# A change to a kernel

A Trainium2 kernel in raw Bass. Each change is traced through the code before it is run; then its result is given, and at the end why.

## The inputs

From the reference program:

~~~python
kernel_name = 'mk_seq_postln_d1_jaxref_r4_5f6fe2'
~~~

The reference program's inputs, by name, type and shape:

~~~text
L0_attn_x: float32 [2, 2048, 256]
L0_attn_Wq: float32 [256, 1024]
L0_attn_Wk: float32 [256, 1024]
L0_attn_Wv: float32 [256, 1024]
L0_attn_Wproj: float32 [1024, 256]
L0_attn_q_rms_w: float32 [64]
L0_attn_k_rms_w: float32 [64]
L0_attn_omega: float32 [16]
L0_attn_u: float32 [16, 64]
L0_ffn_w1_w: float32 [1024, 256]
L0_ffn_w1_s: float32 [1024]
L0_ffn_w2_w: float32 [1024, 256]
L0_ffn_w2_s: float32 [1024]
L0_ffn_h1_w: float32 [1024, 1024]
L0_ffn_h1_s: float32 [1024]
L0_ffn_h2_w: float32 [1024, 1024]
L0_ffn_h2_s: float32 [1024]
L0_ffn_w3_w: float32 [256, 1024]
L0_ffn_w3_s: float32 [256]
~~~

## The kernel

This version passes the check below. Parts that the changes do not touch are left out, as marked.

~~~python
import concourse.bass as bass
from concourse import mybir
from contextlib import ExitStack
F32 = mybir.dt.float32
F32R = mybir.dt.float32r
ACT = mybir.ActivationFunctionType
ALU = mybir.AluOpType
AX = mybir.AxisListType
B, T, C = 2, 2048, 256
H, D = 16, 64
HID = 1024
P = 128
TT = T // P
KC = C // P
QB = 512
NQB = T // QB
# ... lines 17 to 23 left out
UNITS = [(qb, kt) for qb in range(NQB) for kt in range(TQ * (qb + 1))]
# ... lines 25 to 30 left out
NTR = 2 * NQB + NQB
NYM = 3
NXT = TT // 2
PAIRS = H // 2
OUTS = NQB * NYM
# ... lines 36 to 41 stand in the diff
    return sum(1 for qt, _ in MAXES if qt // TQ <= qb)
def segment_steps(main, turned, projected, more, odd, new_x):
    extra = []
    if turned:
        extra += [(0.0, ("values in",)), (0.0, ("bias",))]
        extra += [(0.01 + 0.03 * i, ("turn", i)) for i in range(2 * NQB)]
        last_turn = 0.01 + 0.03 * (2 * NQB - 1)
# ... lines 49 to 55 left out
    if new_x:
        extra += [(0.005 + 0.028 * j, ("new x", j)) for j in range(NXT)]
# ... lines 58 to 62 left out
    if more:
        extra += [(0.60, ("weights",))]
    if main and not odd:
        extra += [(0.12, ("output weights",))]
# ... lines 67 to 91 left out
    assert not outs
    return steps
def attention(nc, x, wq, wk, wv, wproj, q_rms_w, k_rms_w, omega, u, sum_dram):
    ctx = ExitStack()
    with ctx:
# ... lines 97 to 102 left out
        ident = sb("ident", [P, P])
# ... lines 104 to 108 left out
        xt_hi = sb("xt_hi", [P, KC, T], F32R)
        xt_lo = sb("xt_lo", [P, KC, T], F32R)
        w_in = sb("w_in", [P, KC, WCOLS])
        w_hi = sb("w_hi", [P, KC, WCOLS], F32R)
        w_lo = sb("w_lo", [P, KC, WCOLS], F32R)
        wg_tmp = sb("wg_tmp", [P, KC, D])
# ... lines 115 to 124 left out
        bias = [sb(f"bias{i}", [P, TT, NQB]) for i in range(2)]
        away = sb("away", [P, TT, NQB])
# ... lines 127 to 141 left out
        maxes = sb("maxes", [P, TT, NQB])
# ... lines 143 to 149 left out
        one = sb("one", [P, KC])
# ... lines 151 to 154 left out
        ps_v = pb("ps_v")
        ps_p = pb("ps_p")
        ps_t = pb("ps_t")
        ps_y = pb("ps_y")
        s_par = sem("s_par")
        s_cg = sem("s_cg")
        s_cv = sem("s_cv")
        s_ce = sem("s_ce")
        s_pw = sem("s_pw")
        s_const = sem("s_const")
# ... lines 165 to 171 left out
        w_done = sem("w_done")
        wp_load = sem("wp_load")
        wp_done = sem("wp_done")
# ... lines 175 to 187 left out
        dup = [[sem(f"dup{i}{qb}") for qb in range(NQB)] for i in range(2)]
# ... lines 189 to 192 left out
        ex_done = sem("ex_done")
        pv_done = sem("pv_done")
        rc_done = sem("rc_done")
        y_done = sem("y_done")
        ym_full = sem("ym_full")
# ... lines 198 to 203 stand in the diff
                self.w, self.h_w, self.slot, self.other = w, h_w, slot, 1 - slot
                self.pair, self.hp, self.ym, self.yt, self.ym_last, self.new_x = pair, hp, ym, yt, ym_last, new_x
                self.batch = batch
                self.steps = segment_steps(main is not None, turned is not None, projected is not None,
                                           w is not None, slot == 1, new_x)
            def attended(self, ahead):
                return (self.turned, self.other, self.pair + self.slot) if ahead else (self.main, self.slot, self.pair)
        def over_heads(eng, begin, segment, end):
# ... lines 212 to 214 left out
            def pair_of(first, hp, batch):
                g = 2 * (first + hp)
                ym = NXT * (batch + 1) + OUTS * (first + hp)
                yt = NXT * (batch + 1) + NQB * (first + hp)
                h = 2 * hp
                segment(Segment(g, g + 1, g + 2, h + 2, g + 3, h + 3, 0, first + hp, hp, ym, yt, ym, batch=batch))
                return g, h, ym, yt
            for batch in range(B):
                first = batch * PAIRS
                with eng.Fori(0, PAIRS - 2) as hp:
                    g, h, ym, yt = pair_of(first, hp, batch)
                    segment(Segment(g + 1, g + 2, g + 3, h + 3, g + 4, h + 4, 1, first + hp, hp, ym, yt, ym, batch=batch))
                hp = PAIRS - 2
                g, h, ym, yt = pair_of(first, hp, batch)
                more = batch + 1 < B
                segment(Segment(g + 1, g + 2, g + 3, h + 3, g + 4 if more else None, 0, 1, first + hp, hp, ym, yt, ym, batch=batch))
                hp = PAIRS - 1
                g, ym, yt = g + 2, ym + OUTS, yt + NQB
                if more:
                    segment(Segment(g, g + 1, g + 2, 0, g + 3, 1, 0, first + hp, hp, ym + NXT, yt + NXT, ym, new_x=True, batch=batch))
                    segment(Segment(g + 1, g + 2, g + 3, 1, g + 4, 2, 1, first + hp, hp, ym + NXT, yt + NXT, ym, batch=batch))
                else:
                    segment(Segment(g, g + 1, None, 0, None, 0, 0, first + hp, hp, ym, yt, ym, batch=batch))
                    segment(Segment(g + 1, None, None, 0, None, 0, 1, first + hp, hp, ym, yt, ym, batch=batch))
                end(batch)
        block = ctx.enter_context(nc.Block())
        @block.sync
        def _(sp):
# ... lines 243 to 245 left out
            def load_weights(n, h):
                sp.wait_ge(w_done, 1 + 2 * n)
# ... lines 248 to 250 left out
            def load_x_rows(batch, ym, j):
                if j >= 2:
                    sp.wait_ge(ym_full, 1 + ym + j - 1)
                row = batch * T + 2 * j * P
                sp.dma_start(x_rows[j % 2][:], x[row:row + 2 * P, :].rearrange("(t p) c -> p t c", p=P)).then_inc(xr_in[j % 2], 16)
            def load_acc(batch):
                sp.dma_start(acc[:], x[batch * T:(batch + 1) * T, :].rearrange("(t p) c -> p t c", p=P)).then_inc(x_in, 16)
            def begin():
                load_weights(0, 0)
                for j in range(NXT):
                    load_x_rows(0, 0, j)
                load_acc(0)
            def segment(sg):
                if sg.main is not None and sg.slot == 0:
# ... lines 265 to 271 stand in the diff
                        n, s = sg.turned, sg.other
                        cols = slice(qc * QB, (qc + 1) * QB)
                        sp.wait_ge(qk_hi, 1 + 2 * NQB * n + 2 * qc + 1)
                        sp.dma_start(k_split[s][0:D, cols].bitcast(F32), k_ext[s][0:D, cols].bitcast(F32)).then_inc(dup[s][qc], 16)
# ... lines 276 to 284 stand in the diff
                for qb in range(NQB):
                    sp.wait_ge(ym_free, 1 + NXT * B + OUTS * PAIRS * (batch + 1) - NYM * (NQB - 1 - qb))
                    sp.dma_start(sum_dram[batch * T + qb * QB:batch * T + (qb + 1) * QB, :].rearrange("(t p) c -> p t c", p=P),
                                 acc[:, qb * TQ:(qb + 1) * TQ, :]).then_inc(sum_out, 16)
                sp.wait_ge(sum_out, 16 * NQB * (batch + 1))
                if batch + 1 < B:
                    load_acc(batch + 1)
            over_heads(sp, begin, segment, end)
        @block.gpsimd
        def _(gp):
            made = [0]
            def link(ins):
# ... lines 297 to 303 stand in the diff
            link(nc.gpsimd.memset(y_tok[:], 0.0))
            link(nc.gpsimd.memset(power[:], -0.5))
            link(nc.gpsimd.memset(half[:], 0.5))
            link(nc.gpsimd.memset(one[:], 1.0))
            for i in range(2):
                link(nc.gpsimd.memset(values[i][:, :, D:D + 1], 1.0))
            link(nc.gpsimd.memset(w_in[:, :, CG:CG + 1], 0.0))
# ... lines 311 to 318 stand in the diff
                                        base=0, pattern=[[-1, P]], channel_multiplier=1))
            link(nc.gpsimd.memset(k_tok[:, :, R_SHIFT:R_SHIFT + 1], 1.0))
            for r in range(2):
                link(nc.gpsimd.iota(q_tok[:, :, R_BIAS + r:R_BIAS + r + 1], pattern=[[-P, TT], [0, 1]], base=0,
                                   channel_multiplier=-1, allow_small_or_imprecise_dtypes=True))
            link(nc.gpsimd.memset(q_tok[:, :, R_BIAS + 2:R_BIAS + 4], 1.0))
            link(nc.gpsimd.iota(key_no[:], pattern=[[P, TT]], base=0, channel_multiplier=1,
                               allow_small_or_imprecise_dtypes=True))
            link(nc.gpsimd.iota(away[:], pattern=[[P, TT], [-QB, NQB]], base=0, channel_multiplier=1,
                               allow_small_or_imprecise_dtypes=True))
            ytok_rows = y_tok[:].rearrange("p t c -> p (t c)")
            link(nc.gpsimd.iota(ytok_rows[D:D + 2, :], pattern=[[0, NQB], [-1, QB]], base=0, channel_multiplier=0,
                               allow_small_or_imprecise_dtypes=True))
# ... lines 332 to 339 stand in the diff
                gp.wait_ge(pj_full, 1 + NPJ * n)
                nc.gpsimd.tensor_tensor(w_hi[:], w_in[:], one[:].unsqueeze(2).broadcast_to([P, KC, WCOLS]), ALU.mult).then_inc(w_done, 1)
                gp.wait_ge(w_done, 1 + 2 * n + 1)
                nc.gpsimd.tensor_tensor(w_lo[:], w_in[:], w_hi[:].bitcast(F32), ALU.subtract).then_inc(w_done, 1)
            def begin():
                split_weights(0)
            def segment(sg):
                for step in sg.steps:
                    if step[0] == "weights":
                        split_weights(sg.w)
                    if step[0] == "values in":
                        n = sg.turned
                        gp.wait_ge(pj_free, 1 + NPJ * (n + 1))
                        gp.wait_ge(pv_done, BEFORE + NU * (n - 1))
                        nc.gpsimd.tensor_tensor(values[sg.other][:, :, 0:D], raw[:, :, CV:CV + D],
                                                one[:, 0:1].unsqueeze(2).broadcast_to([P, TT, D]), ALU.mult).then_inc(v_in, 1)
                    if step[0] == "square":
                        n = sg.projected
                        gp.wait_ge(pj_free, 1 + NPJ * (n + 1))
                        if sg.turned is not None:
                            gp.wait_ge(tr_free, 1 + NTR * sg.turned + 2 * NQB)
                        nc.gpsimd.tensor_tensor(k_tok[:, :, 0:D], raw[:, :, CK:CK + D], raw[:, :, CK:CK + D], ALU.mult)
                        nc.gpsimd.tensor_tensor(q_tok[:, :, 0:D], raw[:, :, CQ:CQ + D], raw[:, :, CQ:CQ + D], ALU.mult).then_inc(sq_done, 1)
                    if step[0] == "power":
                        n = sg.projected
                        gp.wait_ge(ms_done, n + 2)
# ... lines 366 to 368 left out
                    if step[0] == "output weights":
                        gp.wait_ge(wp_load, 16 * (sg.pair + 1))
                        gp.wait_ge(ym_full, 1 + sg.ym_last)
                        nc.gpsimd.tensor_tensor(wp_hi[:], wp_in[:], one[:, 0:1].broadcast_to([P, C]), ALU.mult).then_inc(wp_done, 1)
                        gp.wait_ge(wp_done, 1 + 2 * sg.pair + 1)
                        nc.gpsimd.tensor_tensor(wp_lo[:], wp_in[:], wp_hi[:].bitcast(F32), ALU.subtract).then_inc(wp_done, 1)
            over_heads(gp, begin, segment, lambda batch: None)
# ... lines 376 to 394 stand in the diff
                        u_ = step[1]
                        n, slot, _ = sg.attended(step[2])
                        qb, kt = UNITS[u_]
                        off = max(0, kt - TQ * qb) * P
                        act.wait_ge(st_full, NU * n + u_ + 1)
                        act.wait_ge(pv_done, BEFORE + NU * n + u_ + 1 - PR)
                        nc.scalar.activation(exps[:, u_ % PR, off:QB], ps_s[u_ % 2][:, off:QB], ACT.Exp,
                                             bias=bias[slot][:, kt, qb:qb + 1]).then_inc(ex_done, 1)
                    if step[0] == "new x":
                        turn_x(step[1], sg.ym - NXT)
                    if step[0] == "project":
# ... lines 406 to 410 left out
                        nc.scalar.activation(raw[:, 2 * j:2 * j + 2, 0:ONE],
                                             ps_p[:, 0:2 * WCOLS].rearrange("p (t c) -> p t c", t=2)[:, :, 0:ONE],
                                             ACT.Copy).then_inc(pj_free, 1)
                    if step[0] == "gate exp":
                        act.wait_ge(gate, 1 + GATE * sg.projected + 2)
                        nc.scalar.activation(g[:, 1, :], g[:, 0, :], ACT.Exp).then_inc(gate_e, 1)
                    if step[0] == "turn":
                        m, i = sg.turned, step[1]
                        cols = slice((i // 2) * QB, (i // 2 + 1) * QB)
                        dst = (k_ext, q_max)[i % 2][sg.other]
                        act.wait_ge(tr_full, 1 + NTR * m + i + 1)
                        nc.scalar.activation(dst[:, cols], ps_t[:], ACT.Copy).then_inc(qk_hi, 1)
                    if step[0] == "out" and step[2] == 0:
                        qb = step[1]
                        act.wait_ge(ym_full, 1 + sg.ym + NYM * qb + 1)
                        nc.scalar.activation(yt_hi[:], ps_y[:], ACT.Copy).then_inc(yt_done, 1)
            over_heads(act, begin, segment, lambda batch: None)
        @block.vector
        def _(dve):
            def softplus(link, x_ap, out_ap, part):
# ... lines 431 to 439 left out
                for k in {2: (13,), 3: (11, 9), 4: (7, 5), 5: (3,)}.get(part, ()):
                    link(nc.vector.scalar_tensor_tensor(p, p, 1.0 / k, z, ALU.add, ALU.mult))
                if part == 5:
                    link(nc.vector.scalar_tensor_tensor(p, p, 1.0, s, ALU.add, ALU.mult))
# ... lines 444 to 449 stand in the diff
                ins.then_inc(s_cv, 1)
                dve.wait_ge(s_cv, count[0])
            dve.wait_ge(s_par, 64)
            dve.wait_ge(s_cg, GP_CONSTANTS)
# ... lines 454 to 457 left out
            dve.wait_ge(s_ce, 1)
# ... lines 459 to 468 left out
            nc.vector.tensor_copy(ident_r[:], ident[:])
# ... lines 470 to 475 left out
            nc.vector.memset(mean_sq[:], 1.0).then_inc(s_const, 1)
            dve.sem_inc(wg_done, 1)
            dve.sem_inc(ms_done, 1)
            dve.sem_inc(gate, 1)
            dve.sem_inc(tr_free, 1)
# ... lines 481 to 494 stand in the diff
                nc.vector.tensor_tensor(wg_tmp[:], w_in[:, :, CK:CK + D],
                                        u_gate[:, bass.ds(h, 1), :].broadcast_to([P, KC, D]), ALU.mult).then_inc(wg_t, 1)
                dve.wait_ge(wg_t, n + 1)
# ... lines 498 to 505 stand in the diff
                gcount = [0]
                def glink(ins):
                    gcount[0] += 1
                    ins.then_inc(gate, 1)
                    dve.wait_ge(gate, 1 + GATE * sg.projected + gcount[0])
                for step in sg.steps:
                    if step[0] == "weights":
                        gate_weights(sg.w, sg.h_w)
                    if step[0] == "new x":
                        turn_x(step[1], sg.yt - NXT)
                    if step[0] == "bias":
                        dve.wait_ge(gate, 1 + GATE * (m + 1))
                        dve.wait_ge(ex_done, BEFORE + NU * (m - 1))
                        nc.vector.tensor_tensor(bias[s][:], away[:], k_tok[:, :, R_BIAS:R_BIAS + 1].broadcast_to([P, TT, NQB]),
# ... lines 520 to 547 left out
                    if step == ("gate c", SOFTPLUS_PARTS + 1):
                        nc.vector.tensor_copy(c_hi[:], c)
                        glink(nc.vector.tensor_copy(jc_hi[:], jc))
                        nc.vector.tensor_tensor(k_tok[:, :, R_BIAS + 1], c, c_hi[:].bitcast(F32), ALU.subtract)
                        glink(nc.vector.tensor_tensor(k_tok[:, :, R_BIAS + 3], jc, jc_hi[:].bitcast(F32), ALU.subtract))
                        assert gcount[0] == GATE
                    if step[0] == "turn":
                        i = step[1]
                        cols = slice((i // 2) * QB, (i // 2 + 1) * QB)
                        dve.wait_ge(qk_hi, 1 + 2 * NQB * m + i + 1)
                        dst, hi = ((k_split[s][D:P, cols], k_ext[s]), (q_ext[s][0:D, cols], q_max[s]))[i % 2]
                        nc.vector.tensor_tensor(dst, ps_t[0:D, :], hi[0:D, cols].bitcast(F32), ALU.subtract).then_inc(tr_free, 1)
                    if step[0] == "max":
# ... lines 561 to 564 left out
                        if v == 0:
                            dve.wait_ge(nm_done, 1 + NQB * m)
# ... lines 567 to 572 left out
                    if step[0] == "shift":
                        qb = step[1]
                        dve.wait_ge(tr_full, 1 + NTR * m + 2 * NQB + qb + 1)
                        nc.vector.tensor_copy(q_ext[s][R_SHIFT:R_SHIFT + 1, qb * QB:(qb + 1) * QB],
                                              ps_t[R_SHIFT:R_SHIFT + 1, :]).then_inc(tr_free, 1)
                    if step[0] == "divide":
                        qb = step[1]
                        pv = ps_v[:, 0:TQ * (D + 1)].rearrange("p (t c) -> p t c", t=TQ)
                        dve.wait_ge(pv_done, BEFORE + NU * n + len([1 for q, _ in UNITS if q <= qb]))
                        dve.wait_ge(y_done, 1 + NQB * n + qb)
                        nc.vector.reciprocal(recip[:], pv[:, :, D]).then_inc(rc_done, 1)
                        dve.wait_ge(rc_done, NQB * n + qb + 1)
                        nc.vector.tensor_tensor(y_tok[:, qb * TQ:(qb + 1) * TQ, second * D:(second + 1) * D],
                                                pv[:, :, 0:D], recip[:].unsqueeze(2).broadcast_to([P, TQ, D]), ALU.mult).then_inc(y_done, 1)
                    if step[0] == "out":
                        qb, i = step[1], step[2]
                        if i == 0:
                            dve.wait_ge(yt_done, sg.yt + qb + 1)
                            nc.vector.tensor_tensor(yt_lo[:], ps_y[:], yt_hi[:].bitcast(F32), ALU.subtract).then_inc(ym_free, 1)
                        else:
                            t0 = qb * TQ + 2 * (i - 1)
                            if qb == 0 and i == 1:
                                dve.wait_ge(x_in, 16 * (sg.batch + 1))
                            dve.wait_ge(ym_full, 1 + sg.ym + NYM * qb + i + 1)
                            nc.vector.tensor_tensor(acc[:, t0:t0 + 2, :], acc[:, t0:t0 + 2, :],
                                                    ps_y[:].rearrange("p (t c) -> p t c", t=2), ALU.add).then_inc(ym_free, 1)
# ... lines 599 to 620 stand in the diff
                    last = nc.tensor.matmul(out, a, c, start=i == 0, stop=i == len(terms) - 1)
                return last
            def segment(sg):
                m, s = sg.turned, sg.other
                for step in sg.steps:
                    if step[0] == "new x":
                        turn_x(step[1], sg.ym - NXT, 1)
                    if step[0] == "scores":
# ... lines 629 to 633 left out
                        if kt == 0:
                            pe.wait_ge(tr_free, 1 + NTR * n + 2 * NQB + qb + 1)
# ... lines 636 to 641 left out
                        q = slice(qb * QB + off, (qb + 1) * QB)
                        k = slice(kt * P, (kt + 1) * P)
# ... lines 644 to 648 left out
                    if step[0] == "values":
# ... lines 650 to 653 left out
                        if kt == 0:
                            pe.wait_ge(y_done, 1 + NQB * n + qb)
                        for t in range(max(0, kt - TQ * qb), TQ):
                            last = nc.tensor.matmul(ps_v[:, t * (D + 1):(t + 1) * (D + 1)],
# ... lines 658 to 662 left out
                    if step[0] == "project":
                        j, p = step[1], sg.projected
                        if j == 0:
                            pe.wait_ge(w_done, 1 + 2 * (p + 1))
                            pe.wait_ge(ym_free, 1 + NXT)
                            if sg.new_x:
                                pe.wait_ge(ym_free, 1 + sg.ym)
                        pe.wait_ge(pj_free, 1 + NPJ * p + j)
                        for t in range(2):
                            tok = slice((2 * j + t) * P, (2 * j + t + 1) * P)
                            last = split_product(ps_p[:, t * WCOLS:(t + 1) * WCOLS],
                                                 [((xt_hi[:, k, tok], xt_lo[:, k, tok]), (w_hi[:, k, :], w_lo[:, k, :]))
                                                  for k in range(KC)])
                        last.then_inc(pj_full, 1)
                    if step[0] == "turn":
# ... lines 678 to 682 left out
                        for t in range(TQ):
                            last = nc.tensor.transpose(ps_t[:, t * P:(t + 1) * P], src[:, (i // 2) * TQ + t, :], ident[:])
                        last.then_inc(tr_full, 1)
                    if step[0] == "max":
                        v = step[1]
                        qt, kc = MAXES[v]
                        if kc == 0 and qt % TQ == 0:
                            pe.wait_ge(qk_hi, 1 + 2 * NQB * m + 2 * (qt // TQ) + 2)
# ... lines 691 to 698 left out
                    if step[0] == "shift":
                        qb = step[1]
                        pe.wait_ge(nm_done, 1 + NQB * m + qb + 1)
                        pe.wait_ge(tr_free, 1 + NTR * m + 2 * NQB + qb)
# ... lines 703 to 707 left out
                    if step[0] == "out":
                        qb, i = step[1], step[2]
                        pe.wait_ge(ym_free, 1 + sg.ym + NYM * qb + i)
                        if i == 0:
                            pe.wait_ge(y_done, 1 + NQB * sg.main + qb + 1)
                            for t in range(TQ):
                                last = nc.tensor.transpose(ps_y[:, t * P:(t + 1) * P], y_tok[:, qb * TQ + t, :], ident[:])
                        else:
                            if qb == 0:
                                pe.wait_ge(wp_done, 1 + 2 * (sg.pair + 1))
                            for t in range(2):
                                tok = slice((2 * (i - 1) + t) * P, (2 * (i - 1) + t + 1) * P)
                                last = split_product(ps_y[:, t * C:(t + 1) * C], [((yt_hi[:, tok], yt_lo[:, tok]), (wp_hi[:], wp_lo[:]))])
                        last.then_inc(ym_full, 1)
            over_heads(pe, begin, segment, lambda batch: None)
NTOK = 512
NBLK = B * T // NTOK
OC = HID // P
# ... lines 726 to 731 left out
        last = nc.tensor.matmul(out, a, c, start=i == 0, stop=i == len(terms) - 1)
    return last
def stage_target(item, half, table):
    hi, lo, row, narrow = table[item]
    if narrow:
        cut = slice((row + 2 * half) * P, (row + 2 * half + 2) * P)
        return [w[:, :, cut].rearrange("p k (o c) -> p o k c", o=2) for w in (hi, lo)]
    return [w[:, 4 * half:4 * half + 4, row * P:(row + 1) * P] for w in (hi, lo)]
def ffn_up(nc, sum_dram, x1_dram, w1_w, w1_s, w2_w, w2_s, h1_w, h1_s, a_dram):
    ctx = ExitStack()
    with ctx:
# ... lines 743 to 748 left out
        ident = sb("up_ident", [P, P])
        stage = [sb(f"up_stage{i}", [P, 8 * P]) for i in range(STAGES)]
        w1_hi, w1_lo = sb("w1_hi", [P, KC, HID], F32R), sb("w1_lo", [P, KC, HID], F32R)
        w2_hi, w2_lo = sb("w2_hi", [P, KC, HID], F32R), sb("w2_lo", [P, KC, HID], F32R)
# ... lines 753 to 759 left out
        x_hi, x_lo = sb("x_hi", [P, KC, NTOK], F32R), sb("x_lo", [P, KC, NTOK], F32R)
# ... lines 761 to 768 left out
        par = sem("up_par")
        made = sem("up_made")
# ... lines 771 to 781 left out
        xt_hi = sem("up_xt_hi")
# ... lines 783 to 793 left out
        rows = [(w, slice(4 * i * P, 4 * (i + 1) * P)) for w in (w1_w, w2_w) for i in range(2)] \
            + [(h1_w, slice(i * P, (i + 1) * P)) for i in range(OC)]
        NW = 2 * len(table)
        FIRST = 8
        assert NW == FIRST + 2 * OC
        def over_blocks(eng, first_x, body):
            first_x(0)
            body(0, True, True)
            with eng.Fori(1, NBLK - 1) as i:
                body(i, True, False)
            body(NBLK - 1, False, False)
        block = ctx.enter_context(nc.Block())
        def load_x(sp, i):
            rows = sum_dram[bass.ds(i * NTOK, NTOK), :].rearrange("(t p) c -> p t c", p=P)
            if not isinstance(i, int) or i > 0:
                sp.wait_ge(x1_out, 16 * i)
            sp.dma_start(x_tok[:], rows).then_inc(x_load, 16)
# ... lines 811 to 814 left out
        def sp_body(i, more, first):
            sp = nc.sync
            if more:
                load_x(sp, i + 1)
            for o in range(OC):
                if more and o == 3:
                    store_x1(sp, i + 1)
                sp.wait_ge(gelu_done, 2 + OC * i + o + 1)
# ... lines 823 to 828 stand in the diff
                if i >= STAGES:
# ... lines 830 to 837 stand in the diff
                sp.wait_ge(s, 1 + 16 * (OC // AR) * NBLK)
        @block.gpsimd
        def _(gp):
            nc.gpsimd.memset(ident[:], 0.0).then_inc(made, 1)
            gp.wait_ge(made, 1)
            nc.gpsimd.affine_select(out=ident[:], in_=ident[:], compare_op=ALU.not_equal, fill=1.0, base=0,
                                    pattern=[[-1, P]], channel_multiplier=1).then_inc(made, 1)
            nc.gpsimd.memset(power[:], -0.5).then_inc(made, 1)
            gp.wait_ge(made, 3)
            def root(i):
                gp.wait_ge(var_done, i + 1)
                nc.gpsimd.tensor_tensor(rs[:, 1, :], rs[:, 0, :], power[:], ALU.pow).then_inc(rs_done, 1)
            def body(i, more, first):
                if more:
                    root(i + 1)
            over_blocks(gp, root, body)
        @block.scalar
        def _(act):
            act.sem_inc(gelu_done, 2)
            for s in stored:
                act.sem_inc(s, 1)
            def weights(r):
                act.wait_ge(wt_full, r + 1)
                out = stage_target(r // 2, r % 2, table)[0]
                src = ps_t[r % 2][:].rearrange("p (o k c) -> p o k c", o=2, k=2) if table[r // 2][3] \
                    else ps_t[r % 2][:].rearrange("p (k c) -> p k c", k=4)
                nc.scalar.activation(out, src, ACT.Copy).then_inc(wt_hi, 1)
            for r in range(FIRST):
                weights(r)
            def turn_x(i):
                for e in range(2):
                    act.wait_ge(xt_full, 2 * i + e + 1)
                    nc.scalar.activation(x_hi[:, :, 2 * e * P:2 * (e + 1) * P],
                                         ps_t[e][:].rearrange("p (k t) -> p k t", k=KC), ACT.Copy).then_inc(xt_hi, 1)
            def body(i, more, first):
                for o in range(OC):
                    if first:
                        weights(FIRST + 2 * o)
                        weights(FIRST + 2 * o + 1)
                    act.wait_ge(l1_full, OC * i + o + 1)
                    if o == 0:
                        act.wait_ge(par, 48)
                    nc.scalar.activation(silu[:, o % 2, :], ps_1[o % 2][:], ACT.Silu, scale=scale[:, 0, o:o + 1]).then_inc(silu_done, 1)
                    act.wait_ge(l1_free, 2 + OC * i + o + 1)
                    nc.scalar.activation(p_hi[:, o, :], prod[:, o % 2, :], ACT.Copy).then_inc(hi_done, 1)
                for o in range(OC):
                    if o == 3 and more:
                        turn_x(i + 1)
# ... lines 886 to 888 left out
                if more:
                    nc.scalar.preload_act_table(ACT.Silu)
            over_blocks(act, turn_x, body)
        @block.vector
        def _(dve):
            dve.sem_inc(xt_free, 2)
            dve.sem_inc(l1_free, 2)
            dve.sem_inc(lo_done, 2)
            def weights(r):
                dve.wait_ge(wt_hi, r + 1)
                hi, lo = stage_target(r // 2, r % 2, table)
# ... lines 900 to 908 stand in the diff
                    last = nc.vector.bn_stats(stats[:, t, :], x_tok[:, t, :])
                last.then_inc(bn_done, 1)
                dve.wait_ge(bn_done, 2 * i + 1)
                nc.vector.memset(rs[:, 0, :], 1.0)
                for t in range(NT):
                    last = nc.vector.bn_aggr(mean_var[:, t, :], stats[:, t, :])
                last.then_inc(bn_done, 1)
                dve.wait_ge(bn_done, 2 * i + 2)
                nc.vector.tensor_scalar(rs[:, 0, :], mean_var[:, :, 1], EPS_LN, None, ALU.add).then_inc(var_done, 1)
                dve.wait_ge(rs_done, i + 1)
                for t in range(NT):
# ... lines 920 to 928 stand in the diff
                    cut = slice(2 * e * P, 2 * (e + 1) * P)
                    nc.vector.tensor_tensor(x_lo[:, :, cut], ps_t[e][:].rearrange("p (k t) -> p k t", k=KC),
                                            x_hi[:, :, cut].bitcast(F32), ALU.subtract).then_inc(xt_free, 1)
            def body(i, more, first):
                for o in range(OC):
# ... lines 934 to 941 stand in the diff
                                                   ALU.mult, ALU.mult).then_inc(l1_free, 1)
# ... lines 943 to 950 stand in the diff
            def weights(r):
                pe.wait_ge(staged[(r // 2) % STAGES], 16 * (r // 2 // STAGES + 1))
                if r >= 2:
                    pe.wait_ge(wt_free, r - 1)
                for q in range(4):
                    last = nc.tensor.transpose(ps_t[r % 2][:, q * P:(q + 1) * P],
                                               stage[(r // 2) % STAGES][:, (4 * (r % 2) + q) * P:(4 * (r % 2) + q + 1) * P], ident[:])
                last.then_inc(wt_full, 1)
            for r in range(FIRST):
                weights(r)
            pe.wait_ge(wt_free, FIRST)
            def turn_x(i):
                pe.wait_ge(ln_done, i + 1)
                for e in range(2):
                    pe.wait_ge(xt_free, 2 * i + e + 1)
                    for k in range(KC):
                        for t in range(2):
                            last = nc.tensor.transpose(ps_t[e][:, (2 * k + t) * P:(2 * k + t + 1) * P],
                                                       x_tok[:, 2 * e + t, k * P:(k + 1) * P], ident[:])
                    last.then_inc(xt_full, 1)
            def body(i, more, first):
                for o in range(OC):
                    col = slice(o * P, (o + 1) * P)
                    if o == 0:
                        pe.wait_ge(xt_free, 2 + 2 * (i + 1))
                    if first:
                        weights(FIRST + 2 * o)
                        weights(FIRST + 2 * o + 1)
                    pe.wait_ge(l1_free, 2 + OC * i + o - 1)
                    split_sum(nc, ps_1[o % 2][:], [((w1_hi[:, k, col], w1_lo[:, k, col]), (x_hi[:, k, :], x_lo[:, k, :])) for k in range(KC)])
                    split_sum(nc, ps_2[o % 2][:], [((w2_hi[:, k, col], w2_lo[:, k, col]), (x_hi[:, k, :], x_lo[:, k, :]))
                                                   for k in range(KC)]).then_inc(l1_full, 1)
                if first:
                    pe.wait_ge(wt_free, NW)
                for o in range(OC):
                    col = slice(o * P, (o + 1) * P)
                    if o == 3 and more:
                        turn_x(i + 1)
# ... lines 989 to 996 left out
            over_blocks(pe, turn_x, body)
def ffn_down(nc, a_dram, x1_dram, h2_w, h2_s, w3_w, w3_s, out):
    ctx = ExitStack()
    with ctx:
# ... lines 1001 to 1006 left out
        ident = sb("dn_ident", [P, P])
# ... lines 1008 to 1025 left out
        par = sem("dn_par")
        made = sem("dn_made")
# ... lines 1028 to 1047 left out
        table = [(h2_hi, h2_lo, i, False) for i in range(OC)] + [(w3_hi, w3_lo, i, False) for i in range(KC)]
        rows = [(h2_w, slice(i * P, (i + 1) * P)) for i in range(OC)] + [(w3_w, slice(i * P, (i + 1) * P)) for i in range(KC)]
        NW = 2 * len(table)
        def over_blocks(eng, split_a, body):
            split_a(0)
            body(0, True, True)
            with eng.Fori(1, NBLK - 1) as i:
                body(i, True, False)
            body(NBLK - 1, False, False)
# ... lines 1057 to 1061 left out
        def sp_body(i, more, first):
# ... lines 1063 to 1065 left out
            if more:
# ... lines 1067 to 1071 left out
        def _(sp):
            sp.dma_start(scale[:], h2_s.rearrange("(o p) -> p o", p=P), allow_slow_non_contiguous=True).then_inc(par, 16)
            sp.dma_start(scale_out[:], w3_s.partition_broadcast(P)).then_inc(par, 16)
# ... lines 1075 to 1080 left out
            over_blocks(sp, lambda i: None, sp_body)
            sp.wait_ge(out_done, 1 + 16 * NBLK)
        @block.gpsimd
        def _(gp):
            nc.gpsimd.memset(power[:], -0.5)
            nc.gpsimd.memset(ident[:], 0.0).then_inc(made, 1)
            gp.wait_ge(made, 1)
            nc.gpsimd.affine_select(out=ident[:], in_=ident[:], compare_op=ALU.not_equal, fill=1.0, base=0,
                                    pattern=[[-1, P]], channel_multiplier=1).then_inc(made, 1)
            def body(i, more, first):
                gp.wait_ge(var_done, i + 1)
                nc.gpsimd.tensor_tensor(rs[:, 1, :], rs[:, 0, :], power[:], ALU.pow).then_inc(rs_done, 1)
            over_blocks(gp, lambda i: None, body)
        @block.scalar
        def _(act):
            act.sem_inc(gelu_done, 2)
            nc.scalar.preload_act_table(ACT.Gelu)
            def weights(r):
                act.wait_ge(wt_full, r + 1)
                nc.scalar.activation(stage_target(r // 2, r % 2, table)[0], ps_t[r % 2][:].rearrange("p (k c) -> p k c", k=4),
                                     ACT.Copy).then_inc(wt_hi, 1)
            for r in range(2):
                weights(r)
            act.wait_ge(par, 32)
            def split_a(i):
                act.wait_ge(a_load, 16 * (i + 1))
                for k in range(OC):
                    if k == 0:
                        act.wait_ge(l3_full, 1 + OC * i)
                    nc.scalar.activation(a_hi[:, k, :], a_in[:, k, :], ACT.Copy).then_inc(ahi_done, 1)
            def body(i, more, first):
                for o in range(OC):
                    for r in weights_at(o) if first else ():
                        weights(r)
# ... lines 1115 to 1120 left out
                    nc.scalar.activation(b_hi[:, o, :], gelu[:, o % 2, :], ACT.Copy).then_inc(bhi_done, 1)
                if more:
                    split_a(i + 1)
            over_blocks(act, split_a, body)
        @block.vector
        def _(dve):
            dve.sem_inc(alo_done, 1)
            dve.sem_inc(blo_done, 2)
            dve.sem_inc(l4_free, 2)
            dve.sem_inc(sum_done, 1)
            dve.sem_inc(out_done, 1)
            def weights(r):
                dve.wait_ge(wt_hi, r + 1)
                hi, lo = stage_target(r // 2, r % 2, table)
                nc.vector.tensor_tensor(lo, ps_t[r % 2][:].rearrange("p (k c) -> p k c", k=4), hi.bitcast(F32),
                                        ALU.subtract).then_inc(wt_free, 1)
            for r in range(2):
                weights(r)
            dve.wait_ge(par, 32)
            def split_a(i, tiles=range(OC)):
                for k in tiles:
                    dve.wait_ge(ahi_done, OC * i + k + 1)
                    nc.vector.tensor_tensor(a_lo[:, k, :], a_in[:, k, :], a_hi[:, k, :].bitcast(F32), ALU.subtract).then_inc(alo_done, 1)
            def body(i, more, first):
                for o in range(OC):
                    for r in weights_at(o) if first else ():
                        weights(r)
                    dve.wait_ge(bhi_done, OC * i + o + 1)
                    nc.vector.tensor_tensor(b_lo[:, o, :], gelu[:, o % 2, :], b_hi[:, o, :].bitcast(F32), ALU.subtract).then_inc(blo_done, 1)
                if more:
# ... lines 1151 to 1153 left out
                for t in range(NT):
                    if more and t > 0:
# ... lines 1156 to 1172 left out
                for t in range(NT):
                    last = nc.vector.tensor_scalar(y[:, t, :], y[:, t, :], mean_var[:, t, 0:1], rs[:, 1, t:t + 1],
                                                   ALU.subtract, ALU.mult)
                last.then_inc(ln_done, 1)
            over_blocks(dve, split_a, body)
        @block.tensor
        def _(pe):
            pe.wait_ge(made, 2)
            pe.sem_inc(l3_full, 1)
            pe.sem_inc(l4_full, 1)
            def weights(r):
                pe.wait_ge(staged[(r // 2) % 2], 16 * (r // 4 + 1))
                if r >= 2:
                    pe.wait_ge(wt_free, r - 1)
                for q in range(4):
                    last = nc.tensor.transpose(ps_t[r % 2][:, q * P:(q + 1) * P],
                                               stage[(r // 2) % 2][:, (4 * (r % 2) + q) * P:(4 * (r % 2) + q + 1) * P], ident[:])
                last.then_inc(wt_full, 1)
            for r in range(2):
                weights(r)
            def body(i, more, first):
                for o in range(OC):
                    col = slice(o * P, (o + 1) * P)
# ... lines 1196 to 1249 left out
~~~

## The check

Each version is built for the chip and then run in the instruction-level simulator with its race detector on. The run must end, and the outputs must be finite and agree with the reference within bounds. A version can fail by a data race, a semaphore race, a deadlock, NaN or inf, wrong values, a read of memory that it has not written, or a refusal by the build. The simulator fills memory that was never written with NaN and refuses most reads of bytes that still belong to an earlier tile. The race detector takes semaphore waits and drains, with what follows from them, as order. Queue order serves between TensorE's matmuls and transposes, except in the row-tile case below; on another engine it does not order a compute instruction's write after an earlier compute instruction's read, whatever the distance. It also counts as data races, when nothing orders them, two engines on one PSUM bank and 32-partition quadrant, reads included; two matmuls from different row tiles of one tiling mode into one bank and quadrant; and two Pool instructions in which different Q7 cores both read or both write the same 16 partitions, the cores being counted from each operand's start partition. A wait on an engine's compute instruction covers its earlier compute instructions. Most reads of SBUF or PSUM bytes last written under another tensor's name are refused, padding included.

## Change 1, to the kernel above

~~~diff
--- before.py
+++ after.py
@@ -36,6 +36,7 @@
 SOFTPLUS_PARTS = 7
 GATE_PARTS = SOFTPLUS_PARTS + 2
 GATE = 23
+IDENT_MADE = 2
 GP_CONSTANTS = 20 + H + 2
 BEFORE = 2 * NU
 def group_end(qb):
@@ -198,6 +199,8 @@
         ym_free = sem("ym_free")
         yt_done = sem("yt_done")
         sum_out = sem("sum_out")
+        def first_bank(j):
+            return (ps_y, ps_v)[j % 2]
         class Segment:
             def __init__(self, main, turned, projected, h_projected, w, h_w, slot, pair=-1, hp=0, ym=0, yt=0, ym_last=0, new_x=False, batch=0):
                 self.main, self.turned, self.projected, self.h_projected = main, turned, projected, h_projected
@@ -265,7 +268,7 @@
                     sp.wait_ge(wp_done, 1 + 2 * sg.pair)
                     sp.dma_start(wp_in[:], wproj[bass.ds(sg.hp * P, P), :]).then_inc(wp_load, 16)
                 if sg.new_x:
-                    for j in range(2):
+                    for j in range(NXT):
                         load_x_rows(1, sg.ym - NXT, j)
                 for qc in range(NQB):
                     if sg.turned is not None:
@@ -276,9 +279,6 @@
                         sp.wait_ge(qk_hi, 1 + 2 * NQB * n + 2 * qc + 2)
                         sp.dma_start(q_twice[s][0:D, cols].bitcast(F32), q_max[s][0:D, cols].bitcast(F32)).then_inc(dup[s][qc], 16)
                         sp.dma_start(q_twice[s][D:P, cols].bitcast(F32), q_max[s][0:D, cols].bitcast(F32)).then_inc(dup[s][qc], 16)
-                    if sg.new_x and qc < NQB - 1:
-                        for j in range(2):
-                            load_x_rows(1, sg.ym - NXT, 2 + 2 * qc + j)
                 if sg.w is not None:
                     load_weights(sg.w, sg.h_w)
             def end(batch):
@@ -297,7 +297,12 @@
                 made[0] += 1
                 ins.then_inc(s_cg, 1)
                 gp.wait_ge(s_cg, made[0])
+            gp.sem_inc(w_done, 1)
+            gp.sem_inc(wp_done, 1)
             link(nc.gpsimd.memset(ident[:], 0.0))
+            link(nc.gpsimd.affine_select(out=ident[:], in_=ident[:], compare_op=ALU.not_equal, fill=1.0, base=0,
+                                        pattern=[[-1, P]], channel_multiplier=1))
+            assert made[0] == IDENT_MADE
             link(nc.gpsimd.memset(mask_f[:], 0.0))
             link(nc.gpsimd.memset(k_tok[:], 0.0))
             link(nc.gpsimd.memset(q_tok[:], 0.0))
@@ -311,8 +316,6 @@
             link(nc.gpsimd.memset(w_in[:, :, ONE:ONE + 1], 0.0))
             for h in range(H):
                 link(nc.gpsimd.memset(slopes[:, h:h + 1], 2.0 ** (-0.5 * (h + 1))))
-            link(nc.gpsimd.affine_select(out=ident[:], in_=ident[:], compare_op=ALU.not_equal, fill=1.0, base=0,
-                                        pattern=[[-1, P]], channel_multiplier=1))
             link(nc.gpsimd.affine_select(out=mask_f[:, 0, :], in_=mask_f[:, 0, :], compare_op=ALU.is_ge, fill=NEG,
                                         base=0, pattern=[[1, P]], channel_multiplier=-1))
             link(nc.gpsimd.affine_select(out=mask_f[:, 1, :], in_=mask_f[:, 1, :], compare_op=ALU.is_ge, fill=NEG,
@@ -332,8 +335,6 @@
             assert made[0] == GP_CONSTANTS
             gp.wait_ge(s_cv, 2)
             nc.gpsimd.tensor_tensor(u_norm[:, 1, :], u_norm[:, 0, :], half[:], ALU.pow).then_inc(s_pw, 1)
-            gp.sem_inc(w_done, 1)
-            gp.sem_inc(wp_done, 1)
             def split_weights(n):
                 gp.wait_ge(w_load, 48 * (n + 1))
                 gp.wait_ge(wg_done, n + 2)
@@ -376,19 +377,19 @@
         @block.scalar
         def _(act):
             nc.scalar.preload_act_table(ACT.Exp)
-            act.wait_ge(s_cv, 4)
-            nc.scalar.activation(g[:, 1, :], g[:, 0, :], ACT.Exp).then_inc(s_ce, 1)
             act.sem_inc(pj_free, 1)
             act.sem_inc(v_in, 1)
             act.sem_inc(qk_hi, 1)
             act.sem_inc(ex_done, BEFORE)
-            def turn_x(j, ym):
+            def turn_x(j, ym, bank=ps_y):
                 act.wait_ge(ym_full, 1 + ym + j + 1)
                 nc.scalar.activation(xt_hi[:, :, j * 2 * P:(j + 1) * 2 * P],
-                                     ps_y[:].rearrange("p (k t) -> p k t", k=KC), ACT.Copy).then_inc(yt_done, 1)
+                                     bank[:].rearrange("p (k t) -> p k t", k=KC), ACT.Copy).then_inc(yt_done, 1)
             def begin():
                 for j in range(NXT):
-                    turn_x(j, 0)
+                    turn_x(j, 0, first_bank(j))
+                act.wait_ge(s_cv, 4)
+                nc.scalar.activation(g[:, 1, :], g[:, 0, :], ACT.Exp).then_inc(s_ce, 1)
             def segment(sg):
                 for step in sg.steps:
                     if step[0] == "scores":
@@ -444,6 +445,14 @@
                 if part == 6:
                     link(nc.vector.tensor_scalar(r, x_ap, 0.0, None, ALU.max))
                     link(nc.vector.scalar_tensor_tensor(out_ap, p, 2.0, r, ALU.mult, ALU.add))
+            def turn_x(j, yt, bank=ps_y):
+                dve.wait_ge(yt_done, yt + j + 1)
+                cols = slice(j * 2 * P, (j + 1) * 2 * P)
+                nc.vector.tensor_tensor(xt_lo[:, :, cols], bank[:].rearrange("p (k t) -> p k t", k=KC),
+                                        xt_hi[:, :, cols].bitcast(F32), ALU.subtract).then_inc(ym_free, 1)
+            dve.sem_inc(ym_free, 1)
+            for j in range(NXT):
+                turn_x(j, 0, first_bank(j))
             count = [0]
             def link(ins):
                 count[0] += 1
@@ -481,14 +490,8 @@
             dve.sem_inc(mx_free, 2)
             dve.sem_inc(nm_done, 1)
             dve.sem_inc(y_done, 1)
-            dve.sem_inc(ym_free, 1)
             dve.sem_inc(nrm, 1)
             dve.wait_ge(s_const, 1)
-            def turn_x(j, yt):
-                dve.wait_ge(yt_done, yt + j + 1)
-                cols = slice(j * 2 * P, (j + 1) * 2 * P)
-                nc.vector.tensor_tensor(xt_lo[:, :, cols], ps_y[:].rearrange("p (k t) -> p k t", k=KC),
-                                        xt_hi[:, :, cols].bitcast(F32), ALU.subtract).then_inc(ym_free, 1)
             def gate_weights(n, h):
                 dve.wait_ge(w_load, 48 * (n + 1))
                 dve.wait_ge(wg_done, n + 1)
@@ -498,8 +501,6 @@
                 nc.vector.tensor_reduce(w_in[:, :, CG:CG + 1], wg_tmp[:], AX.X, ALU.add).then_inc(wg_done, 1)
             def begin():
                 gate_weights(0, 0)
-                for j in range(NXT):
-                    turn_x(j, 0)
             def segment(sg):
                 n, second = sg.main, sg.slot
                 m, s = sg.turned, sg.other
@@ -599,22 +600,24 @@
             over_heads(dve, begin, segment, lambda batch: None)
         @block.tensor
         def _(pe):
-            pe.wait_ge(s_const, 1)
+            pe.wait_ge(s_cg, IDENT_MADE)
             pe.sem_inc(pj_full, 1)
             pe.sem_inc(tr_full, 1)
             pe.sem_inc(ym_full, 1)
             pe.sem_inc(pv_done, BEFORE)
             def turn_x(j, ym, batch):
                 pe.wait_ge(xr_in[j % 2], 16 * (NXT // 2 * batch + j // 2 + 1))
-                pe.wait_ge(ym_free, 1 + ym + j)
+                pe.wait_ge(ym_free, 1 + ym + (max(0, j - 1) if batch == 0 else j))
+                bank = first_bank(j) if batch == 0 else ps_y
                 for k in range(KC):
                     for t in range(2):
-                        last = nc.tensor.transpose(ps_y[:, (2 * k + t) * P:(2 * k + t + 1) * P],
+                        last = nc.tensor.transpose(bank[:, (2 * k + t) * P:(2 * k + t + 1) * P],
                                                    x_rows[j % 2][:, t, k * P:(k + 1) * P], ident[:])
                 last.then_inc(ym_full, 1)
             def begin():
                 for j in range(NXT):
                     turn_x(j, 0, 0)
+                pe.wait_ge(s_const, 1)
             def split_product(out, pairs):
                 terms = [(a, c) for (ah, al), (ch, cl) in pairs for a, c in ((ah, ch), (ah, cl), (al, ch))]
                 for i, (a, c) in enumerate(terms):
@@ -823,6 +826,7 @@
                 sp.dma_start(a_dram[o * P:(o + 1) * P, bass.ds(i * NTOK, NTOK)], gelu[:, o % AR, :]).then_inc(stored[o % AR], 16)
         @block.sync
         def _(sp):
+            load_x(sp, 0)
             for i, s in enumerate((w1_s, w2_s, h1_s)):
                 sp.dma_start(scale[:, i, :], s.rearrange("(o p) -> p o", p=P), allow_slow_non_contiguous=True).then_inc(par, 16)
             for i, (w, cut) in enumerate(rows):
@@ -830,8 +834,6 @@
                     sp.wait_ge(wt_full, 2 * (i - STAGES + 1))
                 sp.dma_start(stage[i % STAGES][:].rearrange("p (r c) -> p r c", c=w.shape[1]),
                              w[cut, :].rearrange("(r p) c -> p r c", p=P)).then_inc(staged[i % STAGES], 16)
-                if i == 1:
-                    load_x(sp, 0)
             over_blocks(sp, lambda i: store_x1(sp, i), sp_body)
             sp.wait_ge(x1_out, 16 * NBLK)
             for s in stored:
@@ -900,9 +902,6 @@
                 src = ps_t[r % 2][:].rearrange("p (o k c) -> p o k c", o=2, k=2) if table[r // 2][3] \
                     else ps_t[r % 2][:].rearrange("p (k c) -> p k c", k=4)
                 nc.vector.tensor_tensor(lo, src, hi.bitcast(F32), ALU.subtract).then_inc(wt_free, 1)
-            for r in range(FIRST):
-                weights(r)
-            dve.wait_ge(par, 48)
             def normalise_x(i):
                 dve.wait_ge(x_load, 16 * (i + 1))
                 for t in range(NT):
@@ -920,9 +919,10 @@
                     last = nc.vector.tensor_scalar(x_tok[:, t, :], x_tok[:, t, :], mean_var[:, t, 0:1], rs[:, 1, t:t + 1],
                                                    ALU.subtract, ALU.mult)
                 last.then_inc(ln_done, 1)
-            def first_x(i):
-                normalise_x(i)
-                turn_x(i)
+            normalise_x(0)
+            for r in range(FIRST):
+                weights(r)
+            dve.wait_ge(par, 48)
             def turn_x(i):
                 for e in range(2):
                     dve.wait_ge(xt_hi, 2 * i + e + 1)
@@ -934,8 +934,6 @@
                     if first:
                         weights(FIRST + 2 * o)
                         weights(FIRST + 2 * o + 1)
-                    if more and o == OC // 2:
-                        normalise_x(i + 1)
                     dve.wait_ge(silu_done, OC * i + o + 1)
                     dve.wait_ge(lo_done, 2 + OC * i + o - 1)
                     nc.vector.scalar_tensor_tensor(prod[:, o % 2, :], ps_2[o % 2][:], scale[:, 1, o:o + 1], silu[:, o % 2, :],
@@ -943,8 +941,9 @@
                     dve.wait_ge(hi_done, OC * i + o + 1)
                     nc.vector.tensor_tensor(p_lo[:, o, :], prod[:, o % 2, :], p_hi[:, o, :].bitcast(F32), ALU.subtract).then_inc(lo_done, 1)
                 if more:
+                    normalise_x(i + 1)
                     turn_x(i + 1)
-            over_blocks(dve, first_x, body)
+            over_blocks(dve, turn_x, body)
         @block.tensor
         def _(pe):
             pe.wait_ge(made, 2)
~~~

### Trace

1. Hunks, in order.
 - Constant `IDENT_MADE = 2`.
 - `first_bank(j)` returns `ps_y` for even j, `ps_v` for odd.
 - SP, `new_x` segment: all `NXT` = 8 row loads (`x_rows`, `xr_in`) come before the `k_split`/`q_twice` copies; the loads interleaved per qc are removed.
 - Pool: the initial increments of `w_done` and `wp_done` move to the top; the `ident` select becomes link 2.
 - ACT: `turn_x` takes a bank; the constant Exp (`s_cv` 4, `s_ce`) moves behind the eight first turns.
 - DVE: `turn_x` and the `ym_free` increment move ahead of every constant.
 - PE: starts on `s_cg` 2 instead of `s_const`; first turns use two banks; `s_const` is waited for after them.
 - ffn_up SP: `load_x(sp, 0)` first (`x_tok`, `x_load`).
 - ffn_up DVE: `normalise_x(0)` before the first eight weight pieces; `normalise_x(i + 1)` goes from o = 4 to after the loop; `first_x` becomes `turn_x`.

2. Pool count. ident 1, select 2, mask_f, k_tok, q_tok, y_tok, power, half, one give 9; values 11; two `w_in` columns 13; 16 slopes 29; two mask selects 31; k_tok column 32; two iotas 34; q_tok 35; key_no, away, ytok_rows 38. `GP_CONSTANTS` = 20 + 16 + 2 = 38, so the assert holds. `IDENT_MADE` is checked at 2. Each link waits for itself, so PE's `pe.wait_ge(s_cg, IDENT_MADE)` covers both writes of `ident`. PE reads no other constant before `pe.wait_ge(s_const, 1)`.

3. Early `w_done`. SP waits `w_done` >= 1, then fills `w_in` by DMA, which can now overlap Pool's memsets of `w_in[:, :, CG:CG + 1]` and `ONE`. Do the bytes meet? The DMA lines are left out; three transfers (48 counts) bring wq, wk and wv, and the code uses `CQ:CQ + D`, `CK:CK + D`, `CV:CV + D`. CG is separately filled by `tensor_reduce(w_in[:, :, CG:CG + 1]...)`, so it is outside the three, as is ONE. The bytes are disjoint. DVE writes CG only after `s_cg` 38. Pool reads all of `w_in` after its own linked memsets and `w_load` 48. `w_hi` increments come only after `w_load`, so SP's wait at 1 can be met only by the initial increment. For `wp_done`, no printed constant touches `wp_in`; its later increments wait for `wp_load`.

4. Two-bank turns, PE side. Wait is `1 + max(0, j - 1)`: j=0: 1, j=1: 1, j=2: 2, j=4: 4, j=7: 7. DVE's initial increment gives 1 and turn j raises it to j + 2. At j=2 the value 2 means turn 0 has left `ps_y`; at j=4 the value 4 means turn 2 is done; at j=7 the value 7 means turn 5 has left `ps_v`. Each time it is the same bank's last reader, and DVE itself waited for ACT by `yt_done`.

5. Bank conflict between ACT and DVE? ACT reads bank j after `ym_full` j + 2; DVE reads bank j after `yt_done` j + 1. ACT's turn j + 1 is in the other bank. ACT's turn j + 2 needs PE's j + 2, which needs DVE's turn j. The Trainium skill's PSUM page makes two engines on one bank and quadrant an error, reads included; this chain prevents every such pair. The bank choice agrees on all three engines: `first_bank(j)` for batch 0, and `ps_y` for batch 1 (PE passes 1, the others use the default). Closed.

6. `ps_v` afterwards. Can "values" write `ps_v` while turn 7 is still read? Before "values" of a head comes its "project", whose j = 0 holds `pe.wait_ge(ym_free, 1 + NXT)` = 9, reached when DVE's turn 7 is done. Written-bits: the fp32 transposes leave bits set in part of `ps_v`. The start flags of the values matmuls are left out, but every later qb and head begins with bits set by the previous one, so they already must clear or overwrite. `pb("ps_v")` has the same call as `pb("ps_y")`, so 512 columns fit.

7. Startup cycle? PE turns need `s_cg` 2 (Pool, free), `xr_in` (SP, after `w_done` 1, now immediate) and `ym_free` (DVE, first thing). ACT turns need `ym_full`. DVE turns need `yt_done`. Then DVE takes `s_par` and `s_cg`, reaches `s_cv` 4; ACT, through its turns, gives `s_ce`; Pool gives `s_pw` after `s_cv` 2. DVE raises `s_const` and PE goes on. SP's loads j=2..7 wait `ym_full` >= j, met by transpose j - 2, which also frees `x_rows[j % 2]` and had consumed the same semaphore's last count. No cycle.

8. `new_x` segment on SP. Load j = 7 waits `ym_full` >= 1 + ym + 6, transpose j=5, placed at 0.005 + 0.028*5 = 0.145. The copies for the turned head are therefore issued only after that. Does PE need them earlier? Turns write `k_ext`, `q_max`, `k_split[D:P]` and `q_ext` without printed use of `dup`. `q_twice` and `k_split` serve scores of that head, of which PE performs in this segment only those ahead of the next segment. The main head's copies were issued a segment before. Max lines are partly left out; the printed wait there is `qk_hi`, and the last turn stands at 0.01 + 0.03*7 = 0.22. New x transposes need `ym_free`, which depends on ACT and DVE turning, not on SP's copies. What is printed has no cycle.

9. ffn_up start. DVE `normalise_x(0)` waits `x_load` 16 (SP's first instruction) and `rs_done` 1. Pool's `root(0)` waits `var_done` 1 after its own `made` 3, needing nothing from weights. PE and ACT weights wait meanwhile for `wt_free`; then DVE runs the eight. `normalise_x` reads no scale, so `par` behind it is harmless. `turn_x` is defined before `over_blocks(dve, turn_x, body)`. PE's `turn_x(0)` waits `ln_done` 1 and `wt_free` 8 before reusing `ps_t`.

10. Is `x_tok` overwritten by `load_x(1)` while PE still transposes block 0? Twelve row loads precede `over_blocks`; the last waits `wt_full` >= 2 * (12 - STAGES). STAGES is not printed; below 8 that exceeds FIRST and lies behind PE's `turn_x(0)`. The change leaves that wait and `x1_out` in place; normalising earlier removes no wait from SP.

11. Later normalise. SP at o = 3 holds in `store_x1(i + 1)` until `xt_full` 2 * (i + 2), which PE raises behind `ln_done` i + 2. DVE reaches it after its eight products, which wait only `silu_done`, `lo_done`, `hi_done`. `load_x(i + 1)` is issued at the top of the SP body. PE's `turn_x(i + 1)` is in its second loop, at o = 3, and gelu outputs 0 to 2 do not need DVE's `normalise_x(i + 1)`. ACT and DVE then turn. No cycle for i = 0, a middle i, or the last (more False). `mean_var` and `rs[:, 1, :]` of block i + 1 are written after DVE waited `xt_hi` of block i, which descends from `ln_done`; this also orders the write after the earlier same-engine reads.

12. Weighing. The riskiest new access is the odd turn in `ps_v`; it is closed by `1 + max(0, j - 1)` and by `pe.wait_ge(ym_free, 1 + NXT)`. Remaining doubt: the unseen column layout of the weight DMAs against the concurrent `w_in` memsets, and unseen `dup` waits in the `new_x` segment. No fault was found; the forecast is a pass.

Verdict before the run: it passes the check (chance of passing: 88 in 100).

### Result

The version passed the check.

## Why change 1 passed

A near version deadlocked:

~~~text
DeadlockException: Deadlock detected!
simulate(): machine quiescent with 23 timeline(s) still parked — deadlock:
  core 0 I-1007: parked on SemWait { wait: SyncWait { sync_type: semaphore, id: 146, ant_name: Some("ym_full"), wait_mode: sem_ge_imm, wait_value: Some(2), wait_reg: None }, receive_overhead_ns: 8 }
  core 0 I-3840: parked on SemWait { wait: SyncWait { sync_type: semaphore, id: 148, ant_name: Some("yt_done"), wait_mode: sem_ge_imm, wait_value: Some(1), wait_reg: None }, receive_overhead_ns: 7 }
[cut]
~~~

From that version to this one:

~~~diff
--- before.py
+++ after.py
@@ -298,4 +298,6 @@
                 ins.then_inc(s_cg, 1)
                 gp.wait_ge(s_cg, made[0])
+            gp.sem_inc(w_done, 1)
+            gp.sem_inc(wp_done, 1)
             link(nc.gpsimd.memset(ident[:], 0.0))
             link(nc.gpsimd.affine_select(out=ident[:], in_=ident[:], compare_op=ALU.not_equal, fill=1.0, base=0,
@@ -334,6 +336,4 @@
             gp.wait_ge(s_cv, 2)
             nc.gpsimd.tensor_tensor(u_norm[:, 1, :], u_norm[:, 0, :], half[:], ALU.pow).then_inc(s_pw, 1)
-            gp.sem_inc(w_done, 1)
-            gp.sem_inc(wp_done, 1)
             def split_weights(n):
                 gp.wait_ge(w_load, 48 * (n + 1))
~~~

The easiest place to break was the start of attention. The sync queue's `begin()` calls `load_weights(0, 0)` first, and that opens with `sp.wait_ge(w_done, 1 + 2 * n)`, a wait for 1, before any `load_x_rows`. The change also puts eight `turn_x` calls on the vector queue ahead of the constants. Any initial `w_done` increment that depends on those constants would therefore close a cycle.

The near version had that cycle: Pool raised `w_done` only after `gp.wait_ge(s_cv, 2)`. `s_cv` comes from the vector queue, which was held in turn 0 at `yt_done` 1. That needs ACT's turn 0, held at `ym_full` 2, which needs PE's first transpose and so the first x rows, behind the `w_done` wait. The message shows both values: I-1007 on `ym_full` 2 is likely ACT, and I-3840 on `yt_done` 1 is the vector queue's turn 0. The message names no engine, and the `w_done` wait is not in the part printed.

Here `gp.sem_inc(w_done, 1)` stands before Pool's first memset and waits for nothing. In the kernel before the change the late increment was harmless, because the vector queue made its constants before any turn. The rule comes from the code: a queue runs its waits in program order.

On a chip. No chip run of this version is shown, and a pass in the simulator leaves that open.

The trace in hindsight. Step 7 decided it: it follows `xr_in` back to "after `w_done` 1, now immediate", the link whose absence the near run shows as a deadlock. It does not spell out the cycle through `s_cv` that the move avoids.

Step 9 says "PE and ACT weights wait meanwhile for `wt_free`"; ACT's `weights` waits for `wt_full`, and only PE waits for `wt_free`, from r = 2. Step 11 says the products "wait only `silu_done`, `lo_done`, `hi_done`"; in the first block the same loop also waits for `wt_hi`, inside `weights`.

Left-out lines carried the column layout in step 3, the `dup` waits in step 8, STAGES in step 10, and in step 11 the `xt_full` wait in `store_x1` and the second loop's needs. The pass settles these for the simulator only.

To carry over. When work moves ahead of an engine's constants, trace each initial semaphore increment back to its own waits, and, where it depends on those constants, check that no queue needs it before the moved work's inputs can arrive.
